# A change to a kernel

A Trainium2 kernel in Tile. Each change is traced through the code before it is run; then its result is given, and at the end why.

## The inputs

The reference program's inputs, by name, type and shape:

~~~text
x: float32 [12500, 256]
src: int32 [212500]
dst: int32 [212500]
edge_weight: float32 [212500]
L0_gnn_W: float32 [256, 256]
L0_gnn_b: float32 [256]
L0_ffn_gate_w: float32 [256, 8]
L0_ffn_gate_b: float32 [8]
L0_ffn_w1: float32 [8, 256, 1024]
L0_ffn_b1: float32 [8, 1024]
L0_ffn_w2: float32 [8, 1024, 256]
L0_ffn_b2: float32 [8, 256]
~~~

## The kernel

This version passes the check below. Parts that the changes do not touch are left out, as marked.

~~~python
from contextlib import ExitStack
import concourse.bass as bass
import concourse.tile as tile
from concourse import mybir
from concourse.bass import ds, ts
from concourse.masks import make_identity
from concourse._compat import with_exitstack
F32 = mybir.dt.float32
I32 = mybir.dt.int32
U8 = mybir.dt.uint8
AF = mybir.ActivationFunctionType
ALU = mybir.AluOpType
AX = mybir.AxisListType
PSUM = bass.MemoryType.PSUM
DRAM = bass.MemoryType.DRAM
P = 128
N = 12500
D = 256
E = 8
F = 1024
C = 1954
NE = 212500
J = 8
NG = (NE + P * J - 1) // (P * J)
CH = 8
EPS = 1e-5
FLT_MAX = 3.4028234663852886e38
SKIP = 1 << 20
FULL = N // P
TAIL = N - FULL * P
NT = FULL + 1
CHUNKS = [(t, CH, P) for t in range(0, 88, CH)] + [(88, 5, P), (93, 4, P), (FULL, 1, TAIL)]
LCH = [(t, min(CH, FULL - t), P) for t in range(0, FULL, CH)] + [(FULL, 1, TAIL)]
RW = D + 4
PE_ = (C + P - 1) // P
NP_ = E * PE_
FILL = float(1 << 20)
SLOTS = [(2, n) for n in (0, 3, 4, 4, 4, 4, 4, 4, 4, 2)] + [(1, n) for n in (10, 4, 3)]
assert len(SLOTS) == len(CHUNKS) - 1
LEFT = 24
LEAD = 16
AHEAD = 8
LOADED = 20
PACE = {1: 2.3, 2: 3.0}
RB = 5
RAW = RB * len(LCH)
KT = (NE + P - 1) // P
G = 15
GE = G * P
GROUPS = [(k, min(G, KT - k)) for k in range(0, KT, G)]
NGR = len(GROUPS)
PER = NE // N
MARGIN = 768
def groups_of(t):
    return range(max(0, (P * PER * t - MARGIN) // GE),
                 min(NGR - 1, (P * PER * (t + 1) + MARGIN - 1) // GE) + 1)
SLOPE = GE / PER
LOW = -(MARGIN - 1) / PER
HIGH = (GE + MARGIN) / PER
# ... lines 60 to 64 left out
def gnn_moe_kernel(ctx: ExitStack, tc: tile.TileContext, x, src, dst, ew, wT, gb, gate_w, gate_b,
                   w1, b1, w2, b2, out):
    nc = tc.nc
    consts = ctx.enter_context(tc.tile_pool(name="consts", bufs=1))
    dram = ctx.enter_context(tc.tile_pool(name="dram", bufs=1, space=DRAM))
    feat = dram.tile([N, D], F32, name="feat")
    buf = dram.tile([(NP_ + 2) * P, RW], F32, name="buf")
    ident = consts.tile([P, P], F32, name="ident")
    make_identity(nc, ident)
    ones = consts.tile([P, P], F32, name="ones")
    nc.vector.memset(ones, 1.0)
    cols = consts.tile([P, P], F32, name="cols")
    nc.gpsimd.iota(cols, pattern=[[1, P]], base=0, channel_multiplier=0,
                   allow_small_or_imprecise_dtypes=True)
    pcol = consts.tile([P, 1], F32, name="pcol")
    nc.gpsimd.iota(pcol, pattern=[[1, 1]], base=0, channel_multiplier=1,
                   allow_small_or_imprecise_dtypes=True)
    tokc = consts.tile([P, NT], F32, name="tokc")
    nc.gpsimd.iota(tokc, pattern=[[P, NT]], base=0, channel_multiplier=1,
                   allow_small_or_imprecise_dtypes=True)
    upto = consts.tile([P, P], F32, name="upto")
    nc.vector.tensor_scalar(upto, cols, pcol, None, op0=ALU.is_ge)
    before = consts.tile([P, P], F32, name="before")
    nc.vector.tensor_scalar(before, cols, pcol, None, op0=ALU.is_lt)
    mine = consts.tile([P, E], F32, name="mine")
    lo = consts.tile([P, E], F32, name="lo")
    nc.vector.tensor_scalar(mine, cols[:, :E], float(PE_), pcol, op0=ALU.mult, op1=ALU.is_le)
    nc.vector.tensor_scalar(lo, cols[:, :E], 1.0, float(PE_), op0=ALU.add, op1=ALU.mult)
    nc.vector.tensor_scalar(lo, lo, pcol, None, op0=ALU.is_gt)
    nc.vector.tensor_mul(mine, mine, lo)
    page_of = consts.tile([P, 2], F32, name="page_of")
    page0 = consts.tile([P, 1], F32, name="page0")
    tmp8 = consts.tile([P, E], F32, name="tmp8")
    nc.vector.tensor_mul(tmp8, mine, cols[:, :E])
    nc.vector.tensor_reduce(page_of[:, 1:2], tmp8, axis=AX.X, op=ALU.add)
    nc.vector.tensor_scalar(page_of[:, 0:1], pcol, float(P), -float(NP_ * P), op0=ALU.mult,
                            op1=ALU.add)
    nc.vector.tensor_scalar(page0, page_of[:, 1:2], -float(PE_), pcol, op0=ALU.mult, op1=ALU.add)
    nc.vector.tensor_scalar(page0, page0, float(P), None, op0=ALU.mult)
    even = consts.tile([P, 1], F32, name="even")
    nc.vector.tensor_reduce(even, ident.rearrange("p (q a) -> p a q", a=2)[:, 0, :], axis=AX.X,
                            op=ALU.add)
    pair_of = consts.tile([P, 2], F32, name="pair_of")
    nc.vector.tensor_scalar(pair_of, page_of, even, None, op0=ALU.mult)
    need = consts.tile([P, 1], F32, name="need")
    nc.vector.tensor_scalar(need, even, float(P), float(P), op0=ALU.mult, op1=ALU.add)
    n_bad = consts.tile([1, 1], I32, name="n_bad")
    gb_sb = consts.tile([P, D], F32, name="gb_sb")
    wT_sb = consts.tile([P, 2, D], F32, name="wT_sb")
    gw_sb = consts.tile([P, 2, E], F32, name="gw_sb")
    gateb_sb = consts.tile([P, E], F32, name="gateb_sb")
    keep = ctx.enter_context(tc.tile_pool(name="keep", bufs=1))
    run = keep.tile([P, E], F32, name="run")
    posted = keep.tile([P, 1], F32, name="posted")
    place_of = keep.tile([P, 1], F32, name="place_of")
    listed = keep.tile([P, 1], F32, name="listed")
    taken = keep.tile([P, 1], F32, name="taken")
    left_i = keep.tile([1, 1], I32, name="left_i")
    def load_rows(t, src_rows, t0, nt, rows, eng):
        eng.dma_start(t[:rows, :nt, :],
                      src_rows[t0 * P:t0 * P + nt * rows, :].rearrange("(j p) d -> p j d", p=rows))
    def store_rows(dst_rows, t, t0, nt, rows, eng):
        return eng.dma_start(
            dst_rows[t0 * P:t0 * P + nt * rows, :].rearrange("(j p) d -> p j d", p=rows),
            t[:rows, :nt, :])
    def ln_new(pool, n=CH):
        return pool.tile([P, n, 6], F32, name="bn"), pool.tile([P, n, 2], F32, name="mv")
    def ln_stats(ln, x_, j, rows):
        nc.vector.bn_stats(ln[0][:rows, j, :], x_)
        nc.vector.bn_aggr(ln[1][:rows, j, :], ln[0][:rows, j, :])
    def ln_root(pool, v, n, rows):
        s = pool.tile([P, n], F32, name="sd")
        nc.scalar.activation(s[:rows, :], v[:rows, :], AF.Sqrt)
        return s
    def ln_inverse(pool, v, s, n, rows):
        r = pool.tile([P, n], F32, name="rs")
        nc.vector.reciprocal(r[:rows, :], s[:rows, :])
        q = pool.tile([P, n], F32, name="rq")
        nc.vector.tensor_mul(q[:rows, :], r[:rows, :], r[:rows, :])
        nc.vector.tensor_mul(q[:rows, :], q[:rows, :], v[:rows, :])
        nc.vector.tensor_scalar(q[:rows, :], q[:rows, :], -0.5, 1.5, op0=ALU.mult, op1=ALU.add)
        nc.vector.tensor_mul(r[:rows, :], r[:rows, :], q[:rows, :])
        return r
    def ln_scale(pool, ln, nt, rows):
        v = pool.tile([P, nt], F32, name="ve")
        nc.vector.tensor_scalar_add(v[:rows, :], ln[1][:rows, :nt, 1], EPS)
        yield
        s = ln_root(pool, v, nt, rows)
        yield
        return ln_inverse(pool, v, s, nt, rows)
    def through(g):
        while True:
            try:
                next(g)
            except StopIteration as e:
                return e.value
    def ln_apply(xn, x_, ln, r, j, rows):
        nc.vector.tensor_scalar(xn, x_, ln[1][:rows, j, 0:1], r[:rows, j:j + 1], op0=ALU.subtract,
                                op1=ALU.mult)
    class Ffn:
        def __init__(self, p3, p4, ps_m, ps_t, ps_h, ps_y):
            self.p3, self.p4 = p3, p4
            self.ps_m, self.ps_t, self.ps_h, self.ps_y = ps_m, ps_t, ps_h, ps_y
            self.puts, self.sends, self.loads = [], [], []
            self.paired = False
            self.before = None
            nc.vector.memset(run, 0.0)
            nc.vector.memset(posted, 0.0)
            nc.vector.memset(place_of, -1.0)
            nc.vector.memset(listed, 0.0)
            nc.vector.memset(taken, 0.0)
        def fill(self):
            fill = self.p3.tile([P, RW], F32, name="fill", bufs=1)
            nc.vector.memset(fill, FILL)
            v = buf.rearrange("(a p) d -> p a d", p=P)
            for a in range(0, NP_ + 2, 10):
                n = min(10, NP_ + 2 - a)
                nc.sync.dma_start(v[:, a:a + n, :], fill[:, None, :].to_broadcast([P, n, RW]))
                yield
        def psum(self, name):
            return self.ps_m.tile([P, 512], F32, name="ms")
        def route(self, rt, ln, t0, nt, rows):
            p3 = self.p3
            yield
            r = yield from ln_scale(p3, ln, nt, rows)
            o = store_rows(out, rt[:, :, :D], t0, nt, rows, nc.scalar)
            for i in self.sends:
                tc.declare_no_dep(o.ins, i.ins, reason="pages hold tokens of earlier chunks")
            lgs = p3.tile([P, CH, E], F32, name="lgs")
            xn = {}
            def normal(j):
                xn[j] = p3.tile([P, D], F32, name="xn1", bufs=3)
                ln_apply(xn[j][:rows, :], rt[:rows, j, :D], ln, r, j, rows)
# ... lines 198 to 203 left out
            for j in range(nt):
                if j + 2 < nt:
                    normal(j + 2)
                pt = self.ps_t.tile([P, 512], F32, name="pT")
# ... lines 208 to 210 left out
                xT = p3.tile([P, 2, P], F32, name="xT", bufs=3)
# ... lines 212 to 220 left out
            def small(name, last=E, dt=F32):
                t = p3.tile([P, CH, last], dt, name=name)
                return t[:rows, :nt, :]
            def along(t):
                return t.to_broadcast([rows, nt, E])
            def per_e(t):
                return t[:rows, None, :].to_broadcast([rows, nt, E])
# ... lines 228 to 269 left out
            def put(j):
                s = nc.gpsimd.indirect_dma_start(
                    out=buf[:, :], out_offset=bass.IndirectOffsetOnAxis(ap=to[:, j, :], axis=0),
                    in_=rt[:rows, j, :], in_offset=None, bounds_check=NP_ * P - 1, oob_is_err=False)
                for i in self.puts:
                    if i is not self.before:
                        tc.declare_no_dep(s.ins, i.ins, reason="each token has a row of its own")
                for i in self.loads:
                    tc.declare_no_dep(s.ins, i.ins, reason="pages that are read are full")
                self.puts.append(s)
                self.before = s
            self.put = [(put, j) for j in range(nt)]
        def split(self):
            back = self.p3.tile([P, 1], F32, name="back")
            nc.vector.tensor_tensor(back, place_of, taken, op=ALU.is_ge)
            nc.vector.tensor_sub(posted, posted, back)
            nc.vector.tensor_copy(listed, taken)
        def listing(self, of, n, count=False):
# ... lines 288 to 291 left out
            c8 = p3.tile([P, E], F32, name="c8")
            nc.vector.tensor_mul(c8, run, mine)
            c = p3.tile([P, 1], F32, name="c1")
            nc.vector.tensor_reduce(c, c8, axis=AX.X, op=ALU.add)
            nc.vector.tensor_scalar(c, c, float(C), page0, op0=ALU.min, op1=ALU.subtract)
            new = p3.tile([P, 1], F32, name="new")
# ... lines 298 to 301 left out
            if of == 2:
                one = p3.tile([P, 1], F32, name="one")
# ... lines 304 to 309 left out
            at = p3.tile([P, 1], F32, name="at")
# ... lines 311 to 314 left out
            oh = p3.tile([P, 32], F32, name="ohp")
# ... lines 316 to 324 left out
            li = p3.tile([1, 2, 32], I32, name="li", bufs=3)
# ... lines 326 to 331 left out
        def last(self):
            p3 = self.p3
            c8 = p3.tile([P, E], F32, name="c8")
            nc.vector.tensor_mul(c8, run, mine)
            c = p3.tile([P, 1], F32, name="c1")
            nc.vector.tensor_reduce(c, c8, axis=AX.X, op=ALU.add)
            nc.vector.tensor_scalar(c, c, float(C), page0, op0=ALU.min, op1=ALU.subtract)
            some = p3.tile([P, 1], F32, name="some")
# ... lines 340 to 344 left out
            lp = p3.tile([1, E], I32, name="lp", bufs=1)
            nc.vector.tensor_scalar(lp, pi[0:1, :E], float(NP_ * P), None, op0=ALU.add)
            return lp
        def load(self, of, li, i, e=None):
# ... lines 349 to 356 left out
            pg = p4.tile([P, 2, RW], F32, name="pg")
# ... lines 358 to 360 left out
        def weights(self, e):
            p4 = self.p4
            b1_sb = p4.tile([P, F // P], F32, name="b1_sb", bufs=3)
            nc.sync.dma_start(b1_sb, b1[:, ds(e, 1), :].rearrange("p a f -> p (a f)"))
            b2_sb = p4.tile([P, D], F32, name="b2_sb", bufs=3)
            nc.sync.dma_start(b2_sb, b2[ds(e, 1), :].rearrange("a d -> (a d)").partition_broadcast(P))
            w1_sb = p4.tile([P, 2, F], F32, name="w1_sb", bufs=3)
            nc.sync.dma_start(w1_sb, w1[ds(e, 1)].rearrange("a (k p) f -> p (a k) f", p=P))
            w2_sb = p4.tile([P, F // P, D], F32, name="w2_sb", bufs=3)
            nc.sync.dma_start(w2_sb, w2[ds(e, 1)].rearrange("a (f p) d -> p (a f) d", p=P))
            return w1_sb, w2_sb, b1_sb, b2_sb
        def fresh(self, of, pg):
            xg = self.p4.tile([P, 2, D], F32, name="xg")
            for a in range(of):
                nc.vector.tensor_scalar(xg[:, a, :], pg[:, a, :D], pg[:, a, D:D + 1],
                                        pg[:, a, D + 1:D + 2], op0=ALU.subtract, op1=ALU.mult)
            return xg
        def turn(self, of, xg):
            n = of * P
            pt = self.ps_t.tile([P, 512], F32, name="pT")
            for k in range(2):
                for a in range(of):
                    nc.tensor.transpose(pt[:, k * n + a * P:k * n + (a + 1) * P],
                                        xg[:, a, k * P:(k + 1) * P], ident)
            xT = self.p4.tile([P, 4 * P], F32, name="gT")
            nc.scalar.copy(xT[:, :2 * n], pt[:, :2 * n])
            return xT
        def products(self, of, pg, w1_sb, w2_sb, b1_sb, b2_sb, xT, between=None):
            p4, n = self.p4, of * P
            hT = p4.tile([P, F // P, 2 * P], F32, name="hT", bufs=1)
            per = 512 // n
            for f0 in range(0, F // P, per):
                ph = self.ps_h.tile([P, 512], F32, name="ph")
                for f in range(f0, f0 + per):
                    c = (f - f0) * n
                    for k in range(2):
                        nc.tensor.matmul(ph[:, c:c + n], w1_sb[:, k, f * P:(f + 1) * P],
                                         xT[:, k * n:(k + 1) * n], start=(k == 0), stop=(k == 1))
                for f in range(f0, f0 + per):
                    c = (f - f0) * n
                    nc.scalar.activation(hT[:, f, :n], ph[:, c:c + n], AF.Relu, bias=b1_sb[:, f:f + 1])
                yield 1
            if between:
                between()
            py = self.ps_y.tile([P, 2, D], F32, name="py")
            for a in range(of):
                for f in range(F // P):
                    nc.tensor.matmul(py[:, a, :], hT[:, f, a * P:(a + 1) * P], w2_sb[:, f, :],
                                     start=(f == 0), stop=(f == F // P - 1))
                    if f == 3 or f == 7 and a < of - 1:
                        yield 1
            self.out = self.finish(of, pg, py, b2_sb)
        def finish(self, of, pg, py, b2_sb):
            p4 = self.p4
            y = p4.tile([P, 2, D], F32, name="y", bufs=1)
# ... lines 416 to 418 left out
            for a in range(of):
                nc.scalar.activation(y[:, a, :], y[:, a, :], AF.Copy, scale=pg[:, a, D + 2:D + 3])
            yield 1
            fin = p4.tile([P, 2, D], U8, name="fin")
            nc.vector.tensor_scalar(fin[:, :of, :], yv, 0.0, 0.0, op0=ALU.mult, op1=ALU.is_equal)
            hi = p4.tile([P, 2, D], F32, name="hi", bufs=1)
            nc.vector.tensor_scalar(hi[:, :of, :], yv, FLT_MAX, 1e4, op0=ALU.is_gt, op1=ALU.mult)
            z = p4.tile([P, 2, D], F32, name="z")
            zv = z[:, :of, :]
            nc.vector.tensor_scalar(zv, yv, -FLT_MAX, -1e4, op0=ALU.is_lt, op1=ALU.mult)
            yield 1
            nc.vector.tensor_add(zv, zv, hi[:, :of, :])
            nc.vector.copy_predicated(zv, fin[:, :of, :], yv)
            nc.vector.tensor_add(zv, zv, pg[:, :of, :D])
            to = p4.tile([P, 2, 1], I32, name="tok")
            nc.vector.tensor_copy(to[:, :of, :], pg[:, :of, D + 3:RW])
            def send(a):
                s = nc.gpsimd.indirect_dma_start(
                    out=out[:, :], out_offset=bass.IndirectOffsetOnAxis(ap=to[:, a, :], axis=0),
                    in_=z[:, a, :], in_offset=None, bounds_check=N - 1, oob_is_err=False)
                for o in self.sends:
                    if o is not self.before:
                        tc.declare_no_dep(s.ins, o.ins, reason="each token is in one page")
                self.sends.append(s)
                self.before = s
# ... lines 444 to 448 left out
        def page(self, of, li, i):
            got = self.load(of, li, i)
            through(self.products(*got, self.turn(got[0], self.fresh(*got[:2]))))
            through(self.out)
# ... lines 453 to 463 left out
                def between():
                    if e + 1 < E:
                        turned[e + 1] = self.turn(1, news[e + 1])
# ... lines 467 to 480 left out
    with tc.tile_pool(name="edges", bufs=1) as edges:
        src_i = edges.tile([P, NG * J], I32, name="src_i")
        w_sb = edges.tile([P, NG * J], F32, name="w_sb")
        rel = edges.tile([P, NG * J], F32, name="rel")
        win = edges.tile([P, NGR], F32, name="win")
        with tc.tile_pool(name="p2", bufs=32) as p2, tc.tile_pool(name="p2h", bufs=12) as p2h, \
                tc.tile_pool(name="p2o", bufs=2) as p2o, tc.tile_pool(name="p3", bufs=2) as p3, \
                tc.tile_pool(name="p4", bufs=2) as p4, tc.tile_pool(
                    name="ps_e", bufs=2, space=PSUM) as ps_e, tc.tile_pool(
                        name="ps_m", bufs=2, space=PSUM) as ps_m, tc.tile_pool(
                            name="ps_t", bufs=1, space=PSUM) as ps_t, tc.tile_pool(
                                name="ps_h", bufs=2, space=PSUM) as ps_h, tc.tile_pool(
                                    name="ps_y", bufs=1, space=PSUM) as ps_y, tc.manual_schedule():
            ffn = Ffn(p3, p4, ps_m, ps_t, ps_h, ps_y)
            sums, ms, hs = {}, {}, {}
            pool_q, pages = [], []
            def gather(k):
                m = p2.tile([P, D], F32, name="m")
                nc.gpsimd.indirect_dma_start(
                    out=m, out_offset=None, in_=x[:, :] if k < RAW else feat[:, :],
                    in_offset=bass.IndirectOffsetOnAxis(ap=src_i[:, k:k + 1], axis=0))
                ffn.before = None
                ms[k] = m
            def onehot(k):
                h = p2h.tile([P, P], F32, name="h")
                nc.vector.tensor_scalar(h, cols, rel[:, k:k + 1], w_sb[:, k:k + 1], op0=ALU.is_equal,
                                        op1=ALU.mult)
                hs[k] = h
            def product(k):
                j = k % G
                if j == 0:
                    product.pw = ps_e.tile([P, D], F32, name="pw")
                last = j == GROUPS[k // G][1] - 1
                nc.tensor.matmul(product.pw, hs.pop(k), ms.pop(k), start=(j == 0), stop=last)
                if last:
                    ws = p2o.tile([P, D], F32, name="ws", bufs=6)
                    nc.scalar.copy(ws, product.pw)
                    sums[k // G] = ws
            def nodes():
                xs, shifts = [], {}
                def shift(t):
                    for g in groups_of(t) if t < NT else ():
                        s = p2o.tile([P, P], F32, name="s", bufs=8)
                        nc.vector.tensor_scalar(s, cols, float(P * t), win[:, g:g + 1], op0=ALU.add,
                                                op1=ALU.is_equal)
                        shifts[t, g] = s
                for c, (t0, nt, rows) in enumerate(CHUNKS):
                    rt = p3.tile([P, CH, RW], F32, name="rt")
                    ln = ln_new(p3)
                    for t in range(t0, t0 + nt):
                        for i in range(len(xs), min(t + 3, NT)):
                            x_ = p3.tile([P, D], F32, name="xt", bufs=4)
                            r = min(P, N - i * P)
                            nc.scalar.dma_start(x_[:r, :], x[i * P:i * P + r, :])
                            xs.append(x_)
                        if t == 0:
                            shift(t)
                        gs = groups_of(t)
                        while gs[-1] not in sums:
                            yield
                        yield
                        pa = ffn.psum("pa")[:, :2 * P]
                        aT = p2o.tile([P, 2 * P], F32, name="aT")
                        for k in range(2):
                            for g in gs:
                                nc.tensor.matmul(pa[:, k * P:(k + 1) * P],
                                                 sums[g][:, k * P:(k + 1) * P], shifts[t, g],
                                                 start=(g == gs[0]), stop=(g == gs[-1]))
                            yield
                        nc.scalar.copy(aT, pa)
                        shift(t + 1)
                        yield
                        px = ffn.psum("px")[:, :D]
                        for k in range(2):
                            nc.tensor.matmul(px[:rows, :], aT[:, k * P:k * P + rows], wT_sb[:, k, :],
                                             start=(k == 0), stop=(k == 1))
                        x1 = rt[:rows, t - t0, :D]
                        nc.vector.tensor_add(x1, xs[t][:rows, :], px[:rows, :])
                        nc.vector.tensor_add(x1, x1, gb_sb[:rows, :])
                        ln_stats(ln, x1, t - t0, rows)
                    yield from ffn.route(rt, ln, t0, nt, rows)
                    pool_q.extend(ffn.put)
                    if c < len(CHUNKS) - 1 and SLOTS[c][1]:
                        yield from ffn.listing(*SLOTS[c])
                        li = ffn.li
                        while pool_q:
                            yield
                        of, n = SLOTS[c]
                        pages.extend((of, li, i) for i in range(n))
                        yield
            def experts(now):
                ready, work, at = [], None, 0.0
                while pages or ready or work:
                    if pages and len(ready) < 2:
                        ready.append([now[0], ffn.load(*pages.pop(0)), None])
                    if ready and not ready[0][2] and now[0] >= ready[0][0] + LOADED - 3:
                        ready[0][2] = ffn.fresh(*ready[0][1][:2])
                    if not work and ready and now[0] >= max(at, ready[0][0] + LOADED):
                        _, got, xg = ready.pop(0)
                        at = max(at, now[0]) + PACE[got[0]]
                        work = ffn.products(*got, ffn.turn(got[0], xg))
                    elif work and now[0] >= at:
                        at += PACE[got[0]]
                        if next(work, None) is None:
                            work = None
                            outs.append(ffn.out)
                    yield
            dst_i = p3.tile([P, NG * J], I32, name="dst_i", tag="rt")
            dst_f = p3.tile([P, NG * J], F32, name="dst_f", tag="rt")
            base = p3.tile([P, NGR], F32, name="base", bufs=1)
            def minus(t, of):
                a = KT // G * G
                nc.vector.tensor_sub(t[:, :a].rearrange("p (g j) -> p g j", j=G),
                                     dst_f[:, :a].rearrange("p (g j) -> p g j", j=G),
                                     of[:, :KT // G, None].to_broadcast([P, KT // G, G]))
                if a < KT:
                    nc.vector.tensor_sub(t[:, a:KT], dst_f[:, a:KT],
                                         of[:, KT // G:KT // G + 1].to_broadcast([P, KT - a]))
            def places():
                nc.vector.tensor_copy(dst_f, dst_i)
                pb = ffn.psum("pb")[:, :NGR]
                nc.tensor.matmul(pb, ones[0:1, :], dst_f[0:1, 0:KT:G], start=True, stop=True)
                nc.scalar.copy(base, pb)
                minus(rel, base)
                nc.vector.tensor_scalar(win, base, pcol, None, op0=ALU.add)
            def check():
                line = p3.tile([P, NGR], F32, name="line", bufs=1)
                nc.vector.tensor_scalar(line, cols[:, :NGR], SLOPE, None, op0=ALU.mult)
                off = p4.tile([P, NG * J], F32, name="off", tag="w1_sb", bufs=3)
                minus(off, line)
                yield
                good = p4.tile([P, NG * J], F32, name="good", tag="w2_sb", bufs=3)
                gv, rv, ov = good[:, :KT], rel[:, :KT], off[:, :KT]
                nc.vector.tensor_scalar(gv, rv, 0.0, None, op0=ALU.is_ge)
                yield
                for v, a, op in ((rv, float(P - 1), ALU.is_le), (ov, LOW + 0.05, ALU.is_ge),
                                 (ov, HIGH - 0.05, ALU.is_le)):
                    nc.vector.scalar_tensor_tensor(gv, v, a, gv, op0=op, op1=ALU.mult)
                    yield
                cnt = p3.tile([P, 1], F32, name="cnt", bufs=1)
                nc.vector.tensor_reduce(cnt, gv, axis=AX.X, op=ALU.add)
                yield
                pc = ffn.psum("pc")[0:1, 0:1]
                nc.tensor.matmul(pc, ones[:, 0:1], cnt, start=True, stop=True)
                nc.vector.tensor_scalar(n_bad, pc, -1.0, float(P * KT), op0=ALU.mult, op1=ALU.add)
            B = CH + RB
            def table():
                nc.sync.dma_start(src_i, src.rearrange("p g j -> p (g j)"))
                xts, lns, vs, ss, batch, sq = {}, {}, {}, {}, {}, {}
                n = len(LCH)
                for i in range(n + 3):
                    if i < n:
                        t0, nt, rows = LCH[i]
                        xts[i] = p4.tile([P, CH, D], F32, name="xt", tag="w1_sb", bufs=3)
                        load_rows(xts[i], x, t0, nt, rows, nc.sync)
                        for k in range(i * RB, (i + 1) * RB):
                            gather(k)
                    if i == 0:
                        nc.sync.dma_start(dst_i, dst.rearrange("p g j -> p (g j)"))
                        nc.sync.dma_start(w_sb, ew.rearrange("p g j -> p (g j)"))
                    lns[i] = ln_new(p3, B)
                    mv = lns[i][1]
                    if 0 <= i - 1 < n:
                        batch[i - 1] = p3.tile([P, 2, RB], F32, name="sums", bufs=3)
                        for j in range(RB):
                            junk = p3.tile([P, D], F32, name="junk", bufs=1)
                            nc.scalar.activation(junk, ms[(i - 1) * RB + j], AF.Identity,
                                                 accum_out=batch[i - 1][:, 0, j:j + 1])
                    if 0 <= i - 2 < n:
                        sq[i - 2] = p3.tile([P, RB], F32, name="squares")
                        for j in range(RB):
                            junk = p3.tile([P, D], F32, name="junk", bufs=1)
                            nc.scalar.activation(junk, ms[(i - 2) * RB + j], AF.Square,
                                                 bias=batch[i - 2][:, 1, j:j + 1],
                                                 accum_out=sq[i - 2][:, j:j + 1])
                    if i >= 1:
                        r = ln_inverse(p3, vs[i - 1], ss[i - 1], B, P)
                        nb = p3.tile([P, B], F32, name="nb")
                        nc.vector.scalar_tensor_tensor(nb, lns[i - 1][1][:, :, 0], -1.0, r,
                                                       op0=ALU.mult, op1=ALU.mult)
                    if 0 <= i - 1 < n:
                        t0, nt, rows = LCH[i - 1]
                        xt = xts.pop(i - 1)
                        xn = p4.tile([P, CH, D], F32, name="xn", tag="w2_sb", bufs=3)
                        for j in range(nt):
                            if j % 4 == 3:
                                ln_apply(xn[:rows, j, :], xt[:rows, j, :], lns[i - 1], r, j, rows)
                            else:
                                nc.scalar.activation(xn[:rows, j, :], xt[:rows, j, :], AF.Identity,
                                                     bias=nb[:rows, j:j + 1], scale=r[:rows, j:j + 1])
                        store_rows(feat, xn, t0, nt, rows, nc.scalar)
                    if 0 <= i - 3 < n:
                        for j in range(RB):
                            m = ms[(i - 3) * RB + j]
                            nc.scalar.activation(m, m, AF.Identity, bias=nb[:, CH + j:CH + j + 1],
                                                 scale=r[:, CH + j:CH + j + 1])
                    if i == 1:
                        places()
                    nt = 0
                    if i < n:
                        t0, nt, rows = LCH[i]
                        if nt < CH or rows < P:
                            nc.vector.memset(mv[:, :CH, :], 1.0)
                        for j in range(nt):
                            ln_stats(lns[i], xts[i][:rows, j, :], j, rows)
                    else:
                        nc.vector.memset(mv[:, :CH, :], 1.0)
                    if 0 <= i - 1 < n:
                        nc.vector.tensor_scalar(batch[i - 1][:, 1, :], batch[i - 1][:, 0, :], -1.0 / D,
                                                None, op0=ALU.mult)
                    if 0 <= i - 2 < n:
                        nc.vector.tensor_scalar(mv[:, CH:, 0], batch[i - 2][:, 1, :], -1.0, None,
                                                op0=ALU.mult)
                        nc.vector.tensor_scalar(mv[:, CH:, 1], sq[i - 2], 1.0 / D, None, op0=ALU.mult)
                    else:
                        nc.vector.memset(mv[:, CH:, :], 1.0)
                    vs[i] = p3.tile([P, B], F32, name="ve")
                    nc.vector.tensor_scalar_add(vs[i], mv[:, :, 1], EPS)
                    ss[i] = ln_root(p3, vs[i], B, P)
                    if i >= 4:
                        for k in range((i - 4) * RB, (i - 3) * RB):
                            onehot(k)
                            product(k)
                nc.sync.dma_start(wT_sb, wT.rearrange("(k p) o -> p k o", p=P))
                nc.sync.dma_start(gb_sb, gb.partition_broadcast(P))
                nc.sync.dma_start(gw_sb, gate_w.rearrange("(k p) e -> p k e", p=P))
                nc.sync.dma_start(gateb_sb, gate_b.partition_broadcast(P))
                return (n - 1) * RB
            done = table()
            made = done
            now, outs = [RAW], []
            a, b = nodes(), None
            extra = [ffn.fill(), check()]
            alive = True
            while alive or pages or b or outs:
                s = now[0]
                if s < KT:
                    gather(s)
                if pool_q:
                    f, j = pool_q.pop(0)
                    f(j)
                else:
                    for o in outs[:1]:
                        if next(o, None) is None:
                            outs.remove(o)
                while made < min(KT, max(done, s - LEAD) + AHEAD):
                    onehot(made)
                    made += 1
                if done < KT and done <= s - LEAD:
# ... lines 730 to 733 left out
                if alive:
                    alive = next(a, 0) is None
                if pages and not b:
                    b = experts(now)
                if b and next(b, 0) == 0:
                    b = None
                now[0] += 1
            for f, j in pool_q:
                f(j)
            ffn.rest()
    some = nc.values_load(n_bad[0:1, 0:1], min_val=0, max_val=P * KT,
                          skip_runtime_bounds_check_because="a count of edges")
    with tc.If(some > 0):
        acc = dram.tile([N + P, D], F32, name="acc")
        with tc.tile_pool(name="p2z", bufs=1) as pz:
            zeros = pz.tile([P, D], F32, name="zeros")
            nc.vector.memset(zeros, 0.0)
            nc.sync.dma_start(acc[:NT * P, :].rearrange("(j p) d -> p j d", p=P),
                              zeros[:, None, :].to_broadcast([P, NT, D]))
            nc.sync.dma_start(acc[N:, :], zeros)
        with tc.tile_pool(name="p2s", bufs=2) as q, tc.tile_pool(
                name="ps2s", bufs=2, space=PSUM) as qs:
            spare = q.tile([P, 1], F32, name="spare", bufs=1)
            nc.vector.tensor_scalar_add(spare, pcol, float(N))
            with tc.For_i(0, NG, 1) as g:
                s8 = q.tile([P, J], I32, name="s8")
                nc.sync.dma_start(s8, src[:, ds(g, 1), :].rearrange("p a j -> p (a j)"))
                d8i = q.tile([P, J], I32, name="d8i")
                nc.sync.dma_start(d8i, dst[:, ds(g, 1), :].rearrange("p a j -> p (a j)"))
                w8 = q.tile([P, J], F32, name="w8")
                nc.sync.dma_start(w8, ew[:, ds(g, 1), :].rearrange("p a j -> p (a j)"))
                d8 = q.tile([P, J], F32, name="d8")
                nc.vector.tensor_copy(d8, d8i)
                for j in range(J):
                    m = q.tile([P, D], F32, name="sm", bufs=3)
# ... lines 769 to 771 left out
                    mw = q.tile([P, D], F32, name="smw")
                    nc.vector.tensor_scalar_mul(mw, m, w8[:, j:j + 1])
                    d = d8[:, j:j + 1]
                    pd = qs.tile([P, P], F32, name="pd")
                    nc.tensor.transpose(pd, d.to_broadcast([P, P]), ident)
                    same = q.tile([P, P], F32, name="same")
                    nc.vector.tensor_scalar(same, pd, d, None, op0=ALU.is_equal)
                    pm = qs.tile([P, D], F32, name="pm")
                    nc.tensor.matmul(pm, same, mw, start=True, stop=True)
                    sm = q.tile([P, D], F32, name="ssum")
                    nc.scalar.copy(sm, pm)
                    scr = q.tile([P, P], F32, name="scr")
                    dup = q.tile([P, 1], F32, name="dup")
                    nc.vector.scalar_tensor_tensor(scr, same, 1.0, before, op0=ALU.mult,
                                                   op1=ALU.mult, accum_out=dup)
                    nc.vector.tensor_scalar(dup, dup, 0.0, None, op0=ALU.is_gt)
                    away = q.tile([P, 1], F32, name="away")
                    nc.vector.tensor_sub(away, spare, d)
                    nc.vector.tensor_mul(away, away, dup)
                    idx = q.tile([P, 1], I32, name="sidx")
                    nc.vector.tensor_add(idx, away, d)
                    nc.gpsimd.indirect_dma_start(
                        out=acc[:, :], out_offset=bass.IndirectOffsetOnAxis(ap=idx[:, :1], axis=0),
                        in_=sm, in_offset=None, compute_op=ALU.add)
        with tc.tile_pool(name="q3", bufs=2) as p3, tc.tile_pool(name="q4", bufs=2) as p4, \
                tc.tile_pool(name="qs_m", bufs=2, space=PSUM) as ps_m, tc.tile_pool(
                    name="qs_t", bufs=1, space=PSUM) as ps_t, tc.tile_pool(
                        name="qs_h", bufs=2, space=PSUM) as ps_h, tc.tile_pool(
                            name="qs_y", bufs=1, space=PSUM) as ps_y:
            ffn = Ffn(p3, p4, ps_m, ps_t, ps_h, ps_y)
            through(ffn.fill())
            for c, (t0, nt, rows) in enumerate(CHUNKS):
                rt = p3.tile([P, CH, RW], F32, name="rt")
                xt = p3.tile([P, CH, D], F32, name="xt")
                load_rows(xt, x, t0, nt, rows, nc.sync)
                at = p3.tile([P, CH, D], F32, name="at8")
                load_rows(at, acc, t0, nt, rows, nc.sync)
                ln = ln_new(p3)
                for j in range(nt):
                    pt = ps_t.tile([P, 512], F32, name="pT")
                    for k in range(2):
                        nc.tensor.transpose(pt[:, k * P:k * P + rows],
                                            at[:rows, j, k * P:(k + 1) * P], ident[:rows, :rows])
                    aT = p3.tile([P, 2, P], F32, name="qT")
                    nc.scalar.copy(aT[:, :, :rows],
                                   pt[:, :2 * P].rearrange("p (k r) -> p k r", k=2)[:, :, :rows])
                    px = ffn.psum("px")[:, :D]
                    for k in range(2):
                        nc.tensor.matmul(px[:rows, :], aT[:, k, :rows], wT_sb[:, k, :],
                                         start=(k == 0), stop=(k == 1))
                    x1 = rt[:rows, j, :D]
                    nc.vector.tensor_add(x1, xt[:rows, j, :], px[:rows, :])
                    nc.vector.tensor_add(x1, x1, gb_sb[:rows, :])
                    ln_stats(ln, x1, j, rows)
                through(ffn.route(rt, ln, t0, nt, rows))
                for f, j in ffn.put:
                    f(j)
                if c < len(CHUNKS) - 1 and SLOTS[c][1]:
                    through(ffn.listing(*SLOTS[c]))
                    for i in range(SLOTS[c][1]):
                        ffn.page(SLOTS[c][0], ffn.li, i)
            ffn.rest()
def kernel(x, src, dst, edge_weight, L0_gnn_W, L0_gnn_b, L0_ffn_gate_w, L0_ffn_gate_b,
           L0_ffn_w1, L0_ffn_b1, L0_ffn_w2, L0_ffn_b2):
# ... lines 836 to 838 left out
    def by_group(a, mode):
        a = np.pad(np.asarray(a), (0, NG * J * P - NE), mode=mode)
        return np.ascontiguousarray(a.reshape(NG, J, P).transpose(2, 0, 1))
    ins = {
        "x": x,
        "src": by_group(src, "constant"),
        "dst": by_group(dst, "edge"),
        "ew": by_group(edge_weight, "constant"),
        "wT": np.asarray(L0_gnn_W).T,
        "gb": L0_gnn_b,
        "gate_w": L0_ffn_gate_w,
# ... lines 850 to 857 left out
    for name, a in ins.items():
        a = np.ascontiguousarray(a)
        arrays[f"in_{name}"] = a
        args.append(nc.dram_tensor(f"in_{name}", a.shape, mybir.dt.from_np(a.dtype),
                                   kind="ExternalInput").ap())
    args.append(nc.dram_tensor("out_0", (N, D), F32, kind="ExternalOutput").ap())
# ... lines 864 to 868 left out
~~~

## The check

Each version is built for the chip and then run in the instruction-level simulator with its race detector on. The run must end, and the outputs must be finite and agree with the reference within bounds. A version can fail by a data race, a semaphore race, a deadlock, NaN or inf, wrong values, a read of memory that it has not written, or a refusal by the build. The simulator fills memory that was never written with NaN and refuses most reads of bytes that still belong to an earlier tile. Tile gives a tile its slot at its first write; tiles of one tag take their slots in the order in which the code first writes them, while other ready work may be reordered; a deadlock over slots is found when the kernel is built.

## Change 1, to the kernel above

~~~diff
--- before.py
+++ after.py
@@ -42,7 +42,8 @@
 AHEAD = 8
 LOADED = 20
 PACE = {1: 2.3, 2: 3.0}
-RB = 5
+RB = 8
+RS = 4
 RAW = RB * len(LCH)
 KT = (NE + P - 1) // P
 G = 15
@@ -501,10 +502,10 @@
                     in_offset=bass.IndirectOffsetOnAxis(ap=src_i[:, k:k + 1], axis=0))
                 ffn.before = None
                 ms[k] = m
-            def onehot(k):
+            def onehot(k, w=None):
                 h = p2h.tile([P, P], F32, name="h")
-                nc.vector.tensor_scalar(h, cols, rel[:, k:k + 1], w_sb[:, k:k + 1], op0=ALU.is_equal,
-                                        op1=ALU.mult)
+                nc.vector.tensor_scalar(h, cols, rel[:, k:k + 1], w_sb[:, k:k + 1] if w is None else w,
+                                        op0=ALU.is_equal, op1=ALU.mult)
                 hs[k] = h
             def product(k):
                 j = k % G
@@ -513,7 +514,7 @@
                 last = j == GROUPS[k // G][1] - 1
                 nc.tensor.matmul(product.pw, hs.pop(k), ms.pop(k), start=(j == 0), stop=last)
                 if last:
-                    ws = p2o.tile([P, D], F32, name="ws", bufs=6)
+                    ws = p2o.tile([P, D], F32, name="ws", bufs=9)
                     nc.scalar.copy(ws, product.pw)
                     sums[k // G] = ws
             def nodes():
@@ -603,6 +604,13 @@
                 nc.scalar.copy(base, pb)
                 minus(rel, base)
                 nc.vector.tensor_scalar(win, base, pcol, None, op0=ALU.add)
+            def center():
+                pm = ffn.psum("pm")[:, :D]
+                for k in range(2):
+                    nc.tensor.matmul(pm, ones, wT_sb[:, k, :], start=(k == 0), stop=(k == 1))
+                for k in range(2):
+                    nc.vector.scalar_tensor_tensor(wT_sb[:, k, :], pm, -1.0 / D, wT_sb[:, k, :],
+                                                   op0=ALU.mult, op1=ALU.add)
             def check():
                 line = p3.tile([P, NGR], F32, name="line", bufs=1)
                 nc.vector.tensor_scalar(line, cols[:, :NGR], SLOPE, None, op0=ALU.mult)
@@ -626,9 +634,9 @@
             B = CH + RB
             def table():
                 nc.sync.dma_start(src_i, src.rearrange("p g j -> p (g j)"))
-                xts, lns, vs, ss, batch, sq = {}, {}, {}, {}, {}, {}
+                xts, mvs, vs, ss = {}, {}, {}, {}
                 n = len(LCH)
-                for i in range(n + 3):
+                for i in range(n + 2):
                     if i < n:
                         t0, nt, rows = LCH[i]
                         xts[i] = p4.tile([P, CH, D], F32, name="xt", tag="w1_sb", bufs=3)
@@ -638,74 +646,59 @@
                     if i == 0:
                         nc.sync.dma_start(dst_i, dst.rearrange("p g j -> p (g j)"))
                         nc.sync.dma_start(w_sb, ew.rearrange("p g j -> p (g j)"))
-                    lns[i] = ln_new(p3, B)
-                    mv = lns[i][1]
-                    if 0 <= i - 1 < n:
-                        batch[i - 1] = p3.tile([P, 2, RB], F32, name="sums", bufs=3)
-                        for j in range(RB):
-                            junk = p3.tile([P, D], F32, name="junk", bufs=1)
-                            nc.scalar.activation(junk, ms[(i - 1) * RB + j], AF.Identity,
-                                                 accum_out=batch[i - 1][:, 0, j:j + 1])
-                    if 0 <= i - 2 < n:
-                        sq[i - 2] = p3.tile([P, RB], F32, name="squares")
-                        for j in range(RB):
-                            junk = p3.tile([P, D], F32, name="junk", bufs=1)
-                            nc.scalar.activation(junk, ms[(i - 2) * RB + j], AF.Square,
-                                                 bias=batch[i - 2][:, 1, j:j + 1],
-                                                 accum_out=sq[i - 2][:, j:j + 1])
+                        nc.sync.dma_start(wT_sb, wT.rearrange("(k p) o -> p k o", p=P))
+                    ln = ln_new(p3, B)
+                    mvs[i] = mv = ln[1]
+                    raw = range((i - 1) * RB, i * RB) if 0 <= i - 1 < n else ()
+                    for j, k in enumerate(raw[:RS]):
+                        junk = p3.tile([P, D], F32, name="junk", bufs=1)
+                        nc.scalar.activation(junk, ms[k], AF.Identity, scale=-D ** -1.5,
+                                             accum_out=mv[:, CH + j, 0:1])
+                        junk = p3.tile([P, D], F32, name="junk", bufs=1)
+                        nc.scalar.activation(junk, ms[k], AF.Square, scale=D ** -0.5,
+                                             bias=mv[:, CH + j, 0:1],
+                                             accum_out=mv[:, CH + j, 1:2])
                     if i >= 1:
                         r = ln_inverse(p3, vs[i - 1], ss[i - 1], B, P)
-                        nb = p3.tile([P, B], F32, name="nb")
-                        nc.vector.scalar_tensor_tensor(nb, lns[i - 1][1][:, :, 0], -1.0, r,
+                        nb = p3.tile([P, CH], F32, name="nb")
+                        nc.vector.scalar_tensor_tensor(nb, mvs[i - 1][:, :CH, 0], -1.0, r[:, :CH],
                                                        op0=ALU.mult, op1=ALU.mult)
                     if 0 <= i - 1 < n:
                         t0, nt, rows = LCH[i - 1]
                         xt = xts.pop(i - 1)
                         xn = p4.tile([P, CH, D], F32, name="xn", tag="w2_sb", bufs=3)
                         for j in range(nt):
-                            if j % 4 == 3:
-                                ln_apply(xn[:rows, j, :], xt[:rows, j, :], lns[i - 1], r, j, rows)
-                            else:
-                                nc.scalar.activation(xn[:rows, j, :], xt[:rows, j, :], AF.Identity,
-                                                     bias=nb[:rows, j:j + 1], scale=r[:rows, j:j + 1])
+                            nc.scalar.activation(xn[:rows, j, :], xt[:rows, j, :], AF.Identity,
+                                                 bias=nb[:rows, j:j + 1], scale=r[:rows, j:j + 1])
                         store_rows(feat, xn, t0, nt, rows, nc.scalar)
-                    if 0 <= i - 3 < n:
-                        for j in range(RB):
-                            m = ms[(i - 3) * RB + j]
-                            nc.scalar.activation(m, m, AF.Identity, bias=nb[:, CH + j:CH + j + 1],
-                                                 scale=r[:, CH + j:CH + j + 1])
                     if i == 1:
                         places()
+                        center()
                     nt = 0
                     if i < n:
                         t0, nt, rows = LCH[i]
-                        if nt < CH or rows < P:
-                            nc.vector.memset(mv[:, :CH, :], 1.0)
-                        for j in range(nt):
-                            ln_stats(lns[i], xts[i][:rows, j, :], j, rows)
-                    else:
+                    if nt < CH or rows < P:
                         nc.vector.memset(mv[:, :CH, :], 1.0)
-                    if 0 <= i - 1 < n:
-                        nc.vector.tensor_scalar(batch[i - 1][:, 1, :], batch[i - 1][:, 0, :], -1.0 / D,
-                                                None, op0=ALU.mult)
-                    if 0 <= i - 2 < n:
-                        nc.vector.tensor_scalar(mv[:, CH:, 0], batch[i - 2][:, 1, :], -1.0, None,
-                                                op0=ALU.mult)
-                        nc.vector.tensor_scalar(mv[:, CH:, 1], sq[i - 2], 1.0 / D, None, op0=ALU.mult)
-                    else:
+                    for j in range(nt):
+                        ln_stats(ln, xts[i][:rows, j, :], j, rows)
+                    if not raw:
                         nc.vector.memset(mv[:, CH:, :], 1.0)
+                    for j, k in enumerate(raw[RS:]):
+                        ln_stats(ln, ms[k], CH + RS + j, P)
                     vs[i] = p3.tile([P, B], F32, name="ve")
                     nc.vector.tensor_scalar_add(vs[i], mv[:, :, 1], EPS)
                     ss[i] = ln_root(p3, vs[i], B, P)
-                    if i >= 4:
-                        for k in range((i - 4) * RB, (i - 3) * RB):
-                            onehot(k)
+                    if i >= 2:
+                        k0 = (i - 2) * RB
+                        wr = p3.tile([P, RB], F32, name="wr")
+                        nc.vector.tensor_mul(wr, w_sb[:, k0:k0 + RB], r[:, CH:])
+                        for k in range(k0, k0 + RB):
+                            onehot(k, wr[:, k - k0:k - k0 + 1])
                             product(k)
-                nc.sync.dma_start(wT_sb, wT.rearrange("(k p) o -> p k o", p=P))
                 nc.sync.dma_start(gb_sb, gb.partition_broadcast(P))
                 nc.sync.dma_start(gw_sb, gate_w.rearrange("(k p) e -> p k e", p=P))
                 nc.sync.dma_start(gateb_sb, gate_b.partition_broadcast(P))
-                return (n - 1) * RB
+                return n * RB
             done = table()
             made = done
             now, outs = [RAW], []
~~~

### Trace

1. The hunks, in diff order.
 - `RB` 5→8, `RS = 4`: sizes of `RAW`, `B`, and of the `bn`, `mv`, `ve`, `sd`, `rs`, `rq` tiles.
 - `onehot(k, w=None)`: second scalar operand may be another [P,1] column.
 - `ws` bufs 6→9 in `p2o`.
 - `center()`: one `ms` PSUM tile, in-place rewrite of `wT_sb`.
 - `table()`: loop runs n+2 times; `wT_sb` load moves to i == 0; `sums` and `squares` tiles go; ACT writes statistics into `mv`; `nb` becomes [P, CH]; raw rows are no longer normalised in place; new tile `wr`; returns `n * RB`.

2. Counts. FULL = 97 and TAIL = 84. LCH has 13 entries for starts 0..96, plus the tail, so n = 14. RAW = 112, B = 16, KT = 1661, NGR = 111. The loop runs i = 0..15. Products run for i = 2..15 with k0 = 0, 8, ..., 104, so k = 0..111 are all consumed, and `done` = 112 = RAW. The first main gather is k = 112 and the first main product is also k = 112, with j = 112 % 15 = 7, continuing the `product.pw` begun at k = 105.

3. Are there enough `m` slots? At iteration i the live batches are i-2, i-1 and i: 24 tiles against 32. The gather at i reuses batch i-4, whose products were written at i-2. In the main loop `done <= s - LEAD` keeps 17 live. `h` in the table is used at once; later at most 8 are ahead, against 12. Closed.

4. Are 9 `ws` slots enough? The table finishes groups 0..6, seven tiles, before `nodes` reads any. Six slots would have stuck; nine hold them. In the main loop, if the printed guard steps one product a trip from s = 128, group 7 ends at s = 135, 8 at 150, 9 at 165. Group 9 takes group 0's slot. `groups_of(0)` is 0,1 and `groups_of(1)` is 0..2, so group 0's last reader is tile 1, written within about ten trips of s = 112. Later, tile 8 reads groups 8..10 while group 17 comes at about s = 285, 45 trips more slack than with six. Closed.

5. Does `mv` get every byte before `tensor_scalar_add(vs[i], mv[:, :, 1], EPS)`?
 - i = 0: eight `ln_stats` fill 0..7; `raw` is (), so the memset fills 8..15.
 - i = 5: `raw` = 32..39. ACT fills both columns of 8..11; `ln_stats(ln, ms[k], CH + RS + j, P)` fills 12..15, within the 16 rows of `bn`.
 - i = 12: nt = 1, memset of :CH, then one row.
 - i = 13: rows = 84, memset covers the other partitions.
 - i = 14: `nt = 0`, memset of :CH; `raw` = 104..111.
 - i = 15: `raw` is (), both memsets run.
 No byte is missed. The memset of :CH precedes the stats that overwrite it, on the same tile, so Tile orders them.

6. Is the ACT variance right? The first activation accumulates `-D ** -1.5` times x, and Python reads that as -(D^-1.5) = -1/4096. This gives -mean/16. The second computes (x/16 - mean/16)² summed over 256, which is the variance. Its bias reads what the previous ACT instruction wrote. Program order alone would not cover that, since the Trainium skill's VectorE page reports a stale ScalarE accumulator output used as the next op's scale. Tile tracks the write and read of the `mv` slice and supplies the wait. The odd mean in column 0 is read only by `nb`, which takes `:CH`. Closed.

7. Does `r` match the batch? At iteration i, `r` comes from `vs[i-1]`, whose upper half holds `raw` of iteration i-1, that is batch i-2. `k0 = (i - 2) * RB` is the same batch. At i = 15, k0 = 104 pairs with `vs[14]`. `wr` and `rel` are both F32; two pointer scalars of one instruction must share a dtype. `rel` is written by `places()` at i = 1, first used at i = 2. `w_sb` is loaded at i = 0.

8. Is the missing mean subtraction made up? The table now sums w·r·x without the mean. `center()` forms pm[o] as the sum over all 256 inputs, ones.T times both halves, and subtracts pm/D from each column of `wT_sb`. Then x·Wc = (x-mean)·W. Later gathers read `feat`, whose rows are already centred, so Wc gives the same value there. The fallback also uses `wT_sb`; the source of its `m` is left out, and only a centred source would leave it unchanged. Both matmuls precede the updates, and `pm` stays fixed for both halves.

9. Are `center()` operands legal? Output is 256 fp32 columns, one bank. The vector op has one PSUM input, `pm`, and writes `wT_sb` exactly over its own input. The `wT` load is written at i = 0, `center()` at i = 1, after `places()`, which takes the other `ms` buffer. PSUM pools remain 2+2+1+2+1 = 8 banks.

10. Slot cycles among small tiles. `mv` has two slots: `mv` of i first waits on `nb` of i-1, an earlier line. `rs`, `ve`, `sd` and `wr` are read at most one iteration on. `junk` has one slot and is only written, by ACT. `xts[i]` is read at i and i+1 with three slots. `nb[:rows, j:j+1]` has j < 8. No forward dependency.

11. Does the later start disturb `dst_f`? It occupies an `rt` slot, reused by chunk 1's `rt` at tile 8, which needs group 10, s = 180. `fill` has 13 yields and `check` 6. The lines stepping `extra` are probably among those left out; start to tile 8 is now 68 trips instead of 110, still above roughly 20 steps if one is taken each trip. The cadence cannot be confirmed.

12. Space. `ws` adds 3072 bytes; B adds 128; `sums` and `squares` go. Printed tiles, in bytes: consts and keep 6752, edges 20416, p2 32768, p2h 6144, p2o 15360, p4 82144, p3 about 33600, near 197200. The usable figure is about 208 KiB, 212992, leaving near 15800 for left-out small tiles of at most 256 bytes each, twice. A full total cannot be formed, but the net growth is about 2.9 KiB and the room looks adequate.

13. Is `feat` complete before main gathers? The last store is at i = 14, written before k = 112 is gathered, and Tile orders the DRAM tile accesses. Table gathers use `x` for k < 112.

14. Weighing. No printed line yields a fault. The riskiest new access is the raw sum that relies on a centred `wT_sb`; `center()` at i == 1, after the load at i == 0 and before `nodes()`, closes it. Residual doubts are the left-out stepping of `extra` and space. The forecast is a pass.

Verdict before the run: it passes the check (chance of passing: 85 in 100).

### Result

The version passed the check. It also gave the right result on a Trainium2 chip.

## Why change 1 passed

A near version deadlocked:

~~~text
DeadlockException: Deadlock detected!
Tile ws_1909 (needed by I-1910, InstTensorCopy from kernel.py::518) is waiting for a slot of tag 'ws' (without tag= or offset=, a tile's tag is its name) of pool 'p2o' (bufs=6); all of that tag's slots are held by ws_1080, ws_1330, ws_1580, ws_1797, ws_580, ws_830.
[cut]
~~~

From that version to this one:

~~~diff
--- before.py
+++ after.py
@@ -515,5 +515,5 @@
                 nc.tensor.matmul(product.pw, hs.pop(k), ms.pop(k), start=(j == 0), stop=last)
                 if last:
-                    ws = p2o.tile([P, D], F32, name="ws", bufs=6)
+                    ws = p2o.tile([P, D], F32, name="ws", bufs=9)
                     nc.scalar.copy(ws, product.pw)
                     sums[k // G] = ws
~~~

The place most likely to break is the `ws` tag of `p2o`. With `RB = 8`, `table()` multiplies k = 0..111 before `nodes()` reads any sum. Groups of 15 end at k = 14, 29, 44, 59, 74, 89 and 104, so seven `ws` tiles are written, and their readers, the matmuls on `sums[g]`, are written only later. The deciding rule comes from the message and the code: where `tc.manual_schedule()` keeps each engine's written order, as here, a tile gets no slot while all slots of its tag are held by tiles whose last readers come behind its first write on the same engine, or wait for work that does.

The near version has `bufs=6`. Its message names a seventh tile, `ws_1909`, waiting at an `InstTensorCopy`, the `nc.scalar.copy(ws, product.pw)`, with six `ws` tiles holding every slot.

`bufs=9` holds groups 0..6 and also 7 and 8. Group 9 then takes group 0's slot. `groups_of(0)` is 0, 1, `groups_of(1)` is 0..2 and `groups_of(2)` starts at 1, so tile 1 reads group 0 last. It does so in the first trips from s = 112, while k = 149 is multiplied near s = 165 if the left-out lines step once a trip. In the kernel before, `RAW` was 70 and `table()` returned 65, so only groups 0..3 finished there, and six slots sufficed.

The trace in hindsight. Step 4 decides it: seven tiles before any reader, "Six slots would have stuck; nine hold them", of which the near version's run confirms the first half and the pass the second. Step 6 is false in "is read only by `nb`, which takes `:CH`": for the `RS` rows from `CH` on, column 0 is read as the bias of the `AF.Square` activation, and `nb` does not read it. Its conclusion stands. In step 12, "consts and keep 6752" recounts to 6464 + 192 = 6656 with each tile rounded up to 32 bytes. Steps 4 and 11 rest partly on left-out stepping, and step 12 on left-out tiles; the pass settles the space and build-time slot doubts. The source of the fallback's `m` in step 8 is left out, and whether any run enters that branch is not shown.

To carry over. When a change enlarges a prologue that finishes more accumulation groups before their readers are written, count the tiles of that tag finished before the first reader and compare the count with its `bufs`.
